# A change to a kernel

A Trainium2 kernel in raw Bass. Each change is traced through the code before it is run; then its result is given, and at the end why.

## The inputs

From the reference program:

~~~python
kernel_name = 'mk_vit_tower_d1_tok_img768_r4_5d4c5c'
~~~

The reference program's inputs, by name, type and shape:

~~~text
x: float32 [16, 3, 112, 112]
L0_tok_conv1_w: float32 [64, 3, 3, 3]
L0_tok_conv1_b: float32 [64]
L0_tok_gn1_g: float32 [64]
L0_tok_gn1_b: float32 [64]
L0_tok_rconv1_w: float32 [64, 64, 3, 3]
L0_tok_rconv1_b: float32 [64]
L0_tok_gn2_g: float32 [64]
L0_tok_gn2_b: float32 [64]
L0_tok_rconv2_w: float32 [64, 64, 3, 3]
L0_tok_rconv2_b: float32 [64]
L0_tok_proj_w: float32 [192, 64, 16, 16]
L0_tok_proj_b: float32 [192]
L0_tok_row_emb: float32 [256, 192]
L0_tok_col_emb: float32 [256, 192]
L0_attn_Wqkv: float32 [192, 576]
L0_attn_bqkv: float32 [576]
L0_attn_Wproj: float32 [192, 192]
L0_attn_bproj: float32 [192]
L0_ffn_gumbel_weights: float32 [3]
L0_ffn_n1l_g: float32 [192]
L0_ffn_n1l_b: float32 [192]
L0_ffn_n1s_g: float32 [192]
L0_ffn_n1s_b: float32 [192]
L0_ffn_w_qkv: float32 [192, 576]
L0_ffn_w_proj: float32 [192, 192]
L0_ffn_b_proj: float32 [192]
L0_ffn_n2l_g: float32 [192]
L0_ffn_n2l_b: float32 [192]
L0_ffn_n2s_g: float32 [192]
L0_ffn_n2s_b: float32 [192]
L0_ffn_w_fc1: float32 [192, 768]
L0_ffn_b_fc1: float32 [768]
L0_ffn_w_fc2: float32 [768, 192]
L0_ffn_b_fc2: float32 [192]
~~~

## The kernel

This version passes the check below. Parts that the changes do not touch are left out, as marked.

~~~python
import concourse.bass as bass
from concourse import mybir
from contextlib import ExitStack
import numpy as np
F32, F16 = mybir.dt.float32, mybir.dt.float16
ALU, ACT = mybir.AluOpType, mybir.ActivationFunctionType
B, C, P, CH, E = 16, 3, 16, 64, 192
HP = 7
ROWS = B * HP
NPAT = ROWS * HP
SL, WD = 9, 18
PAD = SL * WD
HALF = 8 * P
U = 8
Q = 4
UNITS = NPAT // U
GU = 14
GROUPS = UNITS // GU
# ... lines 19 to 23 left out
WS = 64.0
EPS = 1e-5
TR = 55
DENSE = SL * P
NCH = 6
# ... lines 29 to 32 left out
class Chain:
    def __init__(self, eng, sem, base):
        self.eng, self.sem, self.at = eng, sem, base
    def did(self, ins):
        ins.then_inc(self.sem, 1)
        self.at = self.at + 1
    def wait(self):
        self.eng.wait_ge(self.sem, self.at)
def build_front(nc, a, emb, xs, ts, wrd):
    scr = nc.dram_tensor("x_planes", (12, PLANE), F16)
    wlod = nc.dram_tensor("w_lo", (128, HALF * E), F16)
    with ExitStack() as ctx:
        def sb(name, shape, dt=F32):
            return ctx.enter_context(nc.sbuf_tensor("sb_" + name, shape, dt))
        def sem(name):
            return ctx.enter_context(nc.semaphore(name))
        whi = sb("whi", [128, HALF, E], F16)
        wlo = sb("wlo", [128, 2, WCH, E], F16)
        arena = sb("arena", [128, 2, 2 * G * HALF], F16)
        g2 = arena[:, :, :].rearrange("p b (h g n) -> p b h g n", h=2, g=G)
        f32q = sb("f32q", [128, U * DENSE])
        g1f = f32q[:, 0:U * HALF].rearrange("p (g n) -> p g n", g=U)
        ghl = [sb(f"ghl_{i}", [128, 2, U * PAD], F16) for i in range(2)]
        g2f = sb("g2f", [128, U, HALF])
        im = [sb(f"im_{i}", [KC, U * PAD], F16) for i in range(2)]
        rws = sb("rws", [128, 2, 6, 128], F16)
        w1s = sb("w1s", [KC, 128], F16)
        grp = sb("grp", [128, 128])
        par = sb("par", [128, 7])
        N1, N2 = (0, 1), (2, 3)
# ... lines 63 to 84 stand in the diff
        xhl = b0[0:ROWS, n:n + 12 * 7 * PAD].rearrange("p (q n) -> p q n", q=12)
        n += 12 * 7 * PAD
        fws = b0[:, n:n + 1536].rearrange("p (h t m) -> p h t m", h=2, t=6)
# ... lines 88 to 92 left out
        zt = b0[0:12, n:n + U * PAD]
        wlst = b1[:, 0:HALF * E].rearrange("p (n e) -> p n e", n=HALF)
        stage = [f32q[:, :], b1[:, HALF * E:HALF * E + 2 * U * DENSE].bitcast(F32)]
        wv = wlo[0:TR, :, :, :].rearrange("p a b c -> p (a b c)").bitcast(F32)
        tev = [wv[:, i * U * DENSE:(i + 1) * U * DENSE].rearrange("p (e n) -> p e n", e=U) for i in range(2)]
# ... lines 98 to 104 left out
        rc = [[ctx.enter_context(nc.psum_tensor(f"rc{i}{q}", [128, 512], F32)) for q in range(2)] for i in range(2)]
        c1 = [ctx.enter_context(nc.psum_tensor(f"c1_{q}", [128, 512], F32)) for q in range(2)]
        pj = ctx.enter_context(nc.psum_tensor("pj", [128, 512], F32))
        st = ctx.enter_context(nc.psum_tensor("st", [128, 512], F32))
        s_wld, s_xld, s_wprep, s_w1s = sem("weights_loaded"), sem("x_loaded"), sem("weights_prepared"), sem("w1_placed")
        s_cst, s_xvar, s_xstd, s_xz, s_xhl, s_xch = (sem("constants"), sem("x_var"), sem("x_std"), sem("x_zeroed"),
# ... lines 111 to 120 left out
        s_c1, s_rc = sem("conv1_done"), sem("rconv_done")
        s_ms, s_st, s_rd = ([sem(f"{n}{s}") for s in (1, 2)] for n in ("moments", "group_means", "means_read"))
        s_dch, s_pch, s_sh = ([sem(f"{n}{s}") for s in (1, 2)] for n in ("dve_chain", "pool_chain", "affine"))
# ... lines 124 to 130 stand in the diff
            group(0, 0, True)
            with eng.Fori(0, (GROUPS - 1) // 2) as i:
                group(2 * i + 1, 1, False)
# ... lines 134 to 139 left out
        def _(sp):
# ... lines 141 to 145 left out
            sp.dma_start(grp[:, :], a["grp"]).then_inc(s_wld, 16)
            def load_proj(n, p):
                sp.dma_start(stage[p], a["proj"][:, bass.ds(n * (U * DENSE), U * DENSE)]).then_inc(s_pld[p], 16)
# ... lines 149 to 167 left out
            for c in range(C):
                sp.dma_start(xs.rearrange("(r w) (c n) -> r c w n", w=7, c=C)[:, c], xt[:, c]).then_inc(s_scr, 16)
# ... lines 170 to 194 left out
            sp.dma_start(wlod.ap(), b1[:, 0:HALF * E]).then_inc(s_wst, 16)
            sp.sem_inc(s_emb, 16)
            def load_chunk(g, c):
                sp.wait_ge(s_pc, (g - 1) * NCH + c + 1)
                sp.dma_start(wlo[:, c % 2, 0:CHN[c], :].rearrange("p n e -> p (n e)"),
                             wlod.ap()[:, CHS[c] * E:(CHS[c] + CHN[c]) * E]).then_inc(s_wch[c % 2], 16)
            def group(g, b, first):
                if not first:
                    sp.wait_ge(s_wst, 16)
                for j in range(GU // 2):
# ... lines 205 to 208 left out
                    if not first and j < NCH:
                        load_chunk(g, j)
                if not first:
# ... lines 212 to 252 stand in the diff
                w = wide[s]
                ch = Chain(pool, s_pch[stage_], n * 6)
                mean, sq, (t1, t2, t3, t4, t5) = mst[s][:, 0, :], mst[s][:, 1, :], (tmp[s][:, k, :] for k in range(5))
                bias, gam, bet = (wid[:, stage_, k, 0:w] for k in range(3))
                pool.wait_ge(s_rd[stage_], n + 2)
                ch.did(gp.tensor_tensor(t1, mean, mean, ALU.mult))
                ch.did(gp.tensor_tensor(t2, mean, bias, ALU.subtract))
                ch.wait()
                ch.did(gp.tensor_tensor(t3, sq, t1, ALU.subtract))
                ch.wait()
                ch.did(gp.tensor_tensor(t5, t3, half_neg[:, 0:w], ALU.pow))
                ch.wait()
                ch.did(gp.tensor_tensor(gsc[s][:, :], t5, gam, ALU.mult))
                ch.wait()
                ch.did(gp.tensor_tensor(t4, t2, gsc[s][:, :], ALU.mult))
                ch.wait()
                gp.tensor_tensor(gsh[s][:, :], bet, t4, ALU.subtract).then_inc(s_sh[stage_], 1)
# ... lines 270 to 282 left out
        def _(act):
            def fold_step(i, p, first):
                n = 2 * i + p
                for q in range(2):
                    act.wait_ge(s_fold, 2 * n + q + 1)
                    nc.scalar.activation(whi[:, :, bass.ds(n * U + q * Q, Q)].rearrange("p n e -> p e n"),
                                         rc[p][q][:, :].rearrange("p (e n) -> p e n", e=Q),
                                         ACT.Copy, scale=1.0 / WS).then_inc(s_whi, 1)
# ... lines 291 to 293 left out
                for k, bank in enumerate((c1[0], c1[1], pj)):
                    nc.scalar.activation(tev[p][:, :, 3 * P * k:3 * P * (k + 1)],
                                         bank[0:TR, 0:384].rearrange("p (e n) -> p e n", e=U),
                                         ACT.Copy, scale=1.0 / (WS * WS)).then_inc(s_tev, 1)
# ... lines 298 to 303 left out
            def gelu1(k, q, guard=True):
                act.wait_ge(s_sh[0], k + 1)
                if guard:
                    act.wait_ge(s_sp1, k - 1)
                for m in range(Q):
                    ins = nc.scalar.activation(g1f[:, q * Q + m, :], c1[q][:, m * HALF:(m + 1) * HALF], ACT.Gelu,
                                               bias=gsh[q][:, m:m + 1], scale=gsc[q][:, m:m + 1])
                ins.then_inc(s_g1, 1)
# ... lines 312 to 321 left out
            def gelu2_at(u, q, p):
                s = N2[p]
                act.wait_ge(s_sh[1], u + 1)
                act.wait_ge(s_sp2, 2 * u + q + 1)
                for m in range(Q):
                    ins = nc.scalar.activation(g2f[:, q * Q + m, :], rc[p][q][:, m * HALF:(m + 1) * HALF], ACT.Gelu,
                                               bias=gsh[s][:, q * Q + m:q * Q + m + 1],
                                               scale=gsc[s][:, q * Q + m:q * Q + m + 1])
                ins.then_inc(s_g2, 1)
# ... lines 331 to 337 left out
        def _(pe):
# ... lines 339 to 349 left out
            def run(gen, count=None):
                last = None
                for k, last in enumerate(gen):
                    if count is not None and k + 1 == count:
                        break
                return last
            def fold_step(i, p, first):
                n = 2 * i + p
                pe.wait_ge(s_psp, 2 * n + 2)
                for q in range(2):
                    if not first:
                        pe.wait_ge(s_wlo, 2 * (n - 2) + q + 1)
                    run(bands(rc[p][q][:, :], fws, ghl[p], q)).then_inc(s_fold, 1)
# ... lines 363 to 376 left out
            def conv1(q, p):
                v = im[p][:, :].rearrange("p (g r w) -> p g r w", g=U, r=SL)
                nc.tensor.matmul(c1[q][:, :], w1s[:, :], v[:, q * Q:q * Q + Q, 0:8, 0:P], start=True, stop=True)
                nc.tensor.matmul(c1[q][0:CH, :].rearrange("p (g n) -> p g n", g=Q)[:, :, 0:P], w1s[:, 0:CH],
                                 v[:, q * Q:q * Q + Q, 8, 0:P], start=True, stop=True).then_inc(s_c1, 1)
            def means(stage_, s, n, other):
# ... lines 383 to 391 stand in the diff
                    yield nc.tensor.matmul(pj[0:G, 0:E], g2[:, b, 0, :, n], whi[:, n, :], start=(n == 0), stop=False)
                    yield nc.tensor.matmul(pj[0:G, 0:E], g2[:, b, 0, :, n], wlo[:, c % 2, n - CHS[c], :], start=False, stop=False)
                    yield nc.tensor.matmul(pj[0:G, 0:E], g2[:, b, 1, :, n], whi[:, n, :], start=False, stop=(n == HALF - 1))
            def chunk_waits(g, c):
                if c == 0:
                    pe.wait_ge(s_sp2, 2 * GU * g + 2)
                    pe.wait_ge(s_pjr, g)
                pe.wait_ge(s_wch[c % 2], 16 * ((NCH // 2) * (g - 1) + c // 2 + 1))
            def emit(u, q, p, g, b, first, im_count, s_idx=None):
                k2 = not (first and p == 0)
                pe.wait_ge(s_sp1, 2 * u + q + 1)
                pe.wait_ge(s_g2, 2 * u + q + 1)
                conv = bands(rc[p][q][:, :], rws, ghl[p], q)
# ... lines 405 to 411 left out
                run(conv, 8)
                means(0, N1[q], 2 * u + q + 2, u - (q == 0) if k2 else 0)
                last = run(proj)
                if last is not None and part == 3:
                    last.then_inc(s_pj if c == NCH - 1 else s_pc, 1)
                    if c == NCH - 1:
                        pe.sem_inc(s_pc, 1)
                run(conv, 4)
                if q == 1:
# ... lines 421 to 426 stand in the diff
            def group0(g, b, first):
                def pair(u0, j, first):
# ... lines 429 to 455 left out
            for c in range(NCH):
                chunk_waits(GROUPS, c)
                last = run(project(0, CHS[c], CHS[c] + CHN[c]))
                last.then_inc(s_pj if c == NCH - 1 else s_pc, 1)
        @block.vector
        def _(dve):
# ... lines 462 to 465 left out
            v.tensor_tensor(tst32[:, TR - 1:TR], par[:, 0:1], par[:, 6:7], ALU.add).then_inc(s_wprep, 1)
            dve.wait_ge(s_wprep, 1)
            n = 1
            for src, dst in ((rst32, rws), (fst32, fws), (tst32, tws), (w1st32, w1hl)):
                hi, lo = (dst[:, k].rearrange("p a b -> p (a b)") if len(dst.shape) == 4 else dst[:, k, :] for k in range(2))
                v.tensor_scalar(hi, src, WS, None, ALU.mult).then_inc(s_wprep, 1)
                dve.wait_ge(s_wprep, n + 1)
                v.scalar_tensor_tensor(lo, src, WS, hi, ALU.mult, ALU.subtract).then_inc(s_wprep, 1)
                n += 2
            assert n == W1_READY == W_READY
            def proj_split(i, p, first):
# ... lines 477 to 482 left out
                v.tensor_scalar(hi, src, WS, None, ALU.mult).then_inc(s_psp, 1)
                dve.wait_ge(s_psp, 2 * n + 1)
                v.scalar_tensor_tensor(lo, src, WS, hi, ALU.mult, ALU.subtract).then_inc(s_psp, 1)
# ... lines 486 to 501 left out
            for k in range(21):
                ins = v.bn_aggr(xmv[:, k, :], x6[:, k, :])
            ins.then_inc(s_xhl, 1)
            dve.wait_ge(s_xhl, 1)
            v.tensor_scalar(xsd[:, 0, :], xmv[:, :, 1], 256.0 / 255.0, None, ALU.mult).then_inc(s_xvar, 1)
# ... lines 507 to 513 left out
            v.tensor_scalar(xsd[:, 2, :], xsd[:, 1, :], 1e-6, float(P) ** 0.5, ALU.add, ALU.mult).then_inc(s_xvar, 1)
# ... lines 515 to 517 left out
            for k in range(21):
                t = xt[:, k // 7, k % 7, :]
                v.tensor_scalar(t, t, xmv[:, k, 0:1], xsd[:, 0, k:k + 1], ALU.subtract, ALU.mult).then_inc(s_xch, 1)
# ... lines 521 to 523 left out
            for q in range(6):
                c, pr = q // 2, q % 2
                src = xt[:, c].rearrange("p w (r k j) -> p w r k j", k=2, j=P)[:, :, :, pr, :]
# ... lines 527 to 529 left out
                dve.wait_ge(s_xhl, 2 * q + 2)
                v.tensor_tensor(dst[1], src, dst[0], ALU.subtract).then_inc(s_xhl, 1)
            with dve.Fori(2, FU // 2 - 1) as i:
# ... lines 533 to 540 stand in the diff
                    v.tensor_scalar(wid[:, s, k, :], one, 0.0, par[:, 3 * s + k:3 * s + k + 1], ALU.mult, ALU.add)
            v.tensor_scalar(par[:, 0:1], par[:, 0:1], WS, None, ALU.mult).then_inc(s_wid, 1)
            v.tensor_scalar(par[:, 3:4], par[:, 3:4], WS, None, ALU.mult).then_inc(s_wid, 1)
            dve.wait_ge(s_wid, 2)
            for s in range(2):
                ins = v.tensor_scalar(wid[:, s, 0, :], one, 0.0, par[:, 3 * s:3 * s + 1], ALU.mult, ALU.add)
            ins.then_inc(s_padz, 1)
# ... lines 548 to 550 left out
            v.sem_inc(s_rd[0], 1)
            v.sem_inc(s_rd[1], 1)
            v.sem_inc(s_pjr, 1)
            v.sem_inc(s_sp2, 2)
            def channel_stats(stage_, s, n0, src, at):
                for m in range(Q):
                    v.bn_stats(bn6[s][:, at + m, :], src[:, m * HALF:(m + 1) * HALF]).then_inc(s_dch[stage_], 1)
            def moments(stage_, s, n0):
                ch = Chain(dve, s_dch[stage_], n0)
# ... lines 560 to 574 stand in the diff
                hi, lo = (ghl[p][:, h, :].rearrange("p (g r w) -> p g r w", g=U, r=SL)[:, q * Q:q * Q + Q, :, 1:17]
                          for h in range(2))
                parts = ((slice(0, 128), slice(1, 8), slice(1, 8)), (slice(0, 64), slice(8, 9), slice(0, 1)),
                         (slice(64, 128), slice(0, 1), slice(0, 1)))
                for half, to, at in parts:
                    ins = v.tensor_copy(hi[half, :, to, :], src[half, :, at, :])
                ins.then_inc(s_sp1h, 1)
                dve.wait_ge(s_sp1h, k + 1)
                for half, to, at in parts:
                    ins = v.tensor_tensor(lo[half, :, to, :], src[half, :, at, :], hi[half, :, to, :], ALU.subtract)
                ins.then_inc(s_sp1, 1)
            def split2(k, q, buf, slot):
                dve.wait_ge(s_g2, k + 5)
                src = g2f[:, q * Q:q * Q + Q, :]
# ... lines 589 to 591 left out
                v.tensor_tensor(lo, src, hi, ALU.subtract).then_inc(s_sp2, 1)
            def group(g, b, first):
                def slot(u, q, p, j, head, first):
                    k = 2 * u + q
# ... lines 596 to 602 stand in the diff
                            channel_stats(1, N2[p], None, rc[p][0], 0)
                        else:
                            channel_stats(1, N2[1 - p], None, rc[1 - p][1], Q)
# ... lines 606 to 612 stand in the diff
                               (2 * GU + 2 * p + q - 3) * Q if old else j * U * 2 + (2 * p + q - 3) * Q)
                    if q == 0 and n2:
                        read_means(1, N2[1 - p], u - 1)
# ... lines 616 to 624 left out
            def tokens(g):
                dve.wait_ge(s_pj, g + 2)
                dve.wait_ge(s_emb, 16 * g + 16)
                v.tensor_scalar(tok[:, :], pj[0:G, 0:E], 1.0 / WS, None, ALU.mult).then_inc(s_pjr, 1)
            dve.wait_ge(s_c1, 2)
            channel_stats(0, 0, None, c1[0], 0)
# ... lines 631 to 637 stand in the diff
            group(0, 0, True)
            dve.wait_ge(s_wst, 16)
            with dve.Fori(0, (GROUPS - 1) // 2) as i:
                group(2 * i + 1, 1, False)
                tokens(2 * i)
                group(2 * i + 2, 0, False)
                tokens(2 * i + 1)
# ... lines 645 to 659 stand in the diff
                            d = py - ky + 1
# ... lines 661 to 676 stand in the diff
NT = 8
TI = HP * HP
NH, HS = 12, 16
HID = 4 * E
HC = E // 2
HT = NH // 2
NTOK = NT * 128
LOWEST = float(np.finfo(np.float32).min)
def build_tail(nc, a, emb, xs, wrd, out):
    with ExitStack() as ctx:
        def sb(name, shape, dt=F32):
            return ctx.enter_context(nc.sbuf_tensor("tl_" + name, shape, dt))
        def sem(name):
            return ctx.enter_context(nc.semaphore("t_" + name))
        ident = sb("ident", [128, 128])
        ones = sb("ones", [1, 128])
# ... lines 693 to 697 left out
        wr = sb("wr", [HC, 2, C * P * P + 1])
        wrT = sb("wrT", [128, 6, E])
        brow = sb("brow", [1, 5, E])
# ... lines 701 to 704 left out
        xst = sb("xst", [128, NT, C * P * P])
# ... lines 706 to 709 left out
        st6 = sb("st6", [128, NT, 6])
        mv = sb("mv", [128, NT, 2])
# ... lines 712 to 717 stand in the diff
        pr = [sb(f"pr{i}", [128, NH, 64]) for i in range(2)]
        mx = [sb(f"mx{i}", [128, NH]) for i in range(2)]
# ... lines 720 to 722 left out
        y = sb("y", [128, E])
        yT = sb("yT", [HC, 2, 128])
# ... lines 725 to 731 stand in the diff
        w2 = sb("w2", [128, 6, E])
        w2v = sb("w2v", [128, 3, 6, E])
        gw = sb("gw", [128, 3])
        hid = [big[:, i * 3072:(i + 1) * 3072].rearrange("p (j n) -> p j n", j=6) for i in range(2)]
        bank = [ctx.enter_context(nc.psum_tensor(f"bank{i}", [128, 512], F32)) for i in range(8)]
# ... lines 737 to 740 left out
        wprep = sem("wprep")
        wrt_p, wrt_c = sem("wrT_psum"), sem("wrT_copied")
        AX = mybir.AxisListType
# ... lines 744 to 750 stand in the diff
        y_p, y_c, yt_p, yt_c, o_p, o_c = (sem("y_psum"), sem("y_done"), sem("yT_psum"), sem("yT_copied"),
                                          sem("o_psum"), sem("o_added"))
        h_p, h_c, m_p, m_c = sem("hid_psum"), sem("hid_gelu"), sem("mlp_psum"), sem("mlp_added")
        block = ctx.enter_context(nc.Block())
        @block.sync
        def _(sp):
# ... lines 757 to 759 left out
            sp.dma_start(wr[:, :, :], wrd.rearrange("(e p) n -> p e n", e=2)).then_inc(d_tl, 16)
# ... lines 761 to 763 left out
            ld(brow[:, 1:3, :], a["brow"])
# ... lines 765 to 797 left out
        def _(pool):
            nc.gpsimd.memset(khalf[:, :], -0.5).then_inc(zer, 1)
            nc.gpsimd.memset(ones[:, :], 1.0).then_inc(zer, 1)
# ... lines 801 to 803 left out
            nc.gpsimd.memset(vt[:, :, :, :], 0.0).then_inc(vz, 1)
# ... lines 805 to 807 left out
            def kblocks(at, t):
# ... lines 809 to 812 left out
                for i in range(2):
                    for k in range(2):
                        src = qkT[:, 2 + k, t * 128 + 64 * i:t * 128 + 64 * i + TI]
                        ins = nc.gpsimd.tensor_tensor(
                            kb[n % 2][:, i, k, :, :], src.unsqueeze(1).broadcast_to((HC, HT, TI)),
                            hmask[:, :].unsqueeze(2).broadcast_to((HC, HT, TI)), ALU.mult)
                ins.then_inc(kb_r, 1)
# ... lines 820 to 832 left out
        def _(act):
# ... lines 834 to 888 left out
            act.wait_ge(vz, 1)
# ... lines 890 to 904 left out
        def _(pe):
            mm = nc.tensor.matmul
# ... lines 907 to 932 left out
            for t in range(NT):
# ... lines 934 to 936 left out
                if t >= 4:
                    pe.wait_ge(tk_c, t - 3)
# ... lines 939 to 943 left out
            def transposed(n, m):
                for t in range(NT):
                    pe.wait_ge(ln_x[m], t + 1)
                    if t >= 4:
                        pe.wait_ge(ln_tc, 2 * (n * NT + t - 4) + 2)
                    for k in range(2):
                        last = nc.tensor.transpose(bank[t % 4][0:HC, k * 128:(k + 1) * 128],
                                                   xn[:, t, k * HC:(k + 1) * HC], ident[:, :])
                    last.then_inc(ln_tp, 1)
            def attention(at, n_tc):
                w = wqkv[at]
                pe.wait_ge(ln_tc, n_tc)
                for m in range(4):
                    for hf in range(2):
# ... lines 958 to 960 left out
                        for k in range(2):
                            last = mm(bank[4 + n % 4][0:HC, :], w[:, k, m * HC:(m + 1) * HC],
                                      xT[:, k, 512 * hf:512 * hf + 512], start=(k == 0), stop=(k == 1))
                        last.then_inc(qk_p, 1)
# ... lines 965 to 983 stand in the diff
                    pe.wait_ge(kb_r, n + 1)
                    if n >= 2:
                        pe.wait_ge(sc_r, n - 1)
                    for k in range(2):
                        for i in range(2):
                            last = mm(bank[2 * (n % 2) + k][64 * i:64 * i + 64, 0:HT * TI],
# ... lines 990 to 996 left out
                for t in range(NT + 1):
# ... lines 998 to 1016 left out
                    if t < NT:
                        for j in range(HT):
                            if j % 4 == 0:
                                pe.wait_ge(pt_c, 2 * n + j // 4 + 1)
                            for i in range(2):
                                last = mm(bank[6][64 * i:64 * i + 64, j * 2 * HS:(j + 1) * 2 * HS],
                                          pT[:, j, 64 * i:64 * i + 64], vt[:, 2 * t + i, j, :], start=True, stop=True)
                        last.then_inc(y_p, 1)
                    if t >= 1:
                        pe.wait_ge(yt_c, n)
                        small = at == 1 and t - 1 >= NT // 2
                        wp = wpr[at + small]
                        o = bank[7][:, 256:256 + E]
                        mm(o, ones[:, :], brow[:, 1 + at + small, :], start=True, stop=False)
                        for k in range(2):
# ... lines 1032 to 1038 stand in the diff
            attention(1, 4 * NT)
            transposed(2, 3)
            pe.wait_ge(ln_tc, 6 * NT)
            keep = (E, E, E // 2, E // 3)
            def hidden(v):
                for j in range(6):
# ... lines 1045 to 1047 left out
                    ks = [(k, min(HC, keep[v] - HC * k)) for k in range(2) if keep[v] > HC * k]
                    for x, (k, c) in enumerate(ks):
                        last = mm(bank[n % 4][:, :], w1[0:c, k, j * 128:(j + 1) * 128],
                                  xT[0:c, k, 512 * (v > 0):512 * (v > 0) + 512], start=(x == 0), stop=(x == len(ks) - 1))
                    last.then_inc(h_p, 1)
            def second(v):
                pe.wait_ge(h_c, 6 * v + 6)
                w = keep[v]
                for t in range(4):
# ... lines 1057 to 1061 left out
                    for j in range(6):
                        rhs = w2[:, j, :] if v == 0 else w2v[:, v - 1, j, 0:w]
                        last = mm(o[:, 0:w], hid[v % 2][:, j, t * 128:(t + 1) * 128], rhs, start=False,
# ... lines 1065 to 1072 left out
        def _(dve):
            v = nc.vector
            count = [0]
            def link(ins):
# ... lines 1077 to 1082 stand in the diff
                v.tensor_scalar(ve[:, t:t + 1], mv[:, t, 1:2], EPS, None, ALU.add).then_inc(ln_v[n], 1)
            def normed(n, t, x, dst):
                dve.wait_ge(ln_r[n], t + 1)
                v.tensor_scalar(dst[:, t, :], x[:, t, :], mv[:, t, 0:1], rs[:, t:t + 1], ALU.subtract,
                                ALU.mult).then_inc(ln_x[n], 1)
            dve.wait_ge(d_w, 16 * NW)
            dve.wait_ge(wrt_p, 4)
            v.tensor_tensor(brow[:, 0, :], bank[3][0:1, 0:E], pjb[:, :], ALU.add).then_inc(wprep, 1)
            def token(t):
                dve.wait_ge(tk_p, t + 1)
                v.tensor_tensor(h[:, t, :], bank[4 + t % 4][:, 0:E], embt[:, t, :], ALU.add).then_inc(tk_c, 1)
                dve.wait_ge(tk_c, t + 1)
# ... lines 1095 to 1098 left out
            for k in range(NT // 2):
                dve.wait_ge(d_x[k], 64 + 64 * (k == NT // 2 - 1))
                tiles = embt[:, 2 * k:2 * k + 2, :]
                for m in range(2):
                    link(v.tensor_tensor(tiles, tiles, pos[:, m, :].unsqueeze(1).broadcast_to((128, 2, E)), ALU.add))
                for t in (2 * k, 2 * k + 1):
# ... lines 1105 to 1110 stand in the diff
            for i, c in enumerate((E, E // 2, E // 3)):
                link(v.tensor_scalar(mrow[:, 0:c], mrow[:, 0:c], gw[0:1, i:i + 1], None, ALU.add))
            link(v.tensor_tensor(brow[:, 3, :], brow[:, 2, :], mrow[:, :], ALU.mult))
            link(v.tensor_tensor(brow2[:, 1, :], brow2[:, 0, :], mrow[:, :], ALU.mult))
            link(v.tensor_scalar(wpr[2][:, :, :], wpr[1][:, :, :], gw[0:HC, 0:1], None, ALU.mult))
            for i, c in ((1, HC), (2, E // 3)):
                link(v.scalar_tensor_tensor(wpr[2][0:c, 0, 0:c], wpr[1][0:c, 0, 0:c], gw[0:c, i:i + 1],
                                            wpr[2][0:c, 0, 0:c], ALU.mult, ALU.add))
            v.sem_inc(prp, 1)
            def attention(at, x):
                def soft(t):
# ... lines 1122 to 1128 left out
                    if at == 0:
                        for k in range(2):
                            ins = v.tensor_tensor(p[:, heads[k], 0:TI], src[k],
# ... lines 1132 to 1134 left out
                    for k in range(2):
                        ins = v.tensor_reduce(m[:, heads[k]], src[k], AX.X, ALU.max)
                    link(ins)
                    for k in range(2):
                        ins = v.tensor_tensor(p[:, heads[k], 0:TI], src[k],
                                              m[:, heads[k]].unsqueeze(2).broadcast_to((128, HT, TI)), ALU.subtract)
                    ins.then_inc(sc_r, 1)
                soft(0)
                soft(1)
                for t in range(NT + 1):
# ... lines 1145 to 1152 left out
                    if t < NT:
                        dve.wait_ge(y_p, n + 1)
                        dve.wait_ge(dch, count[0])
                        v.tensor_tensor(y[:, :].rearrange("p (a b) -> p a b", a=NH),
                                        bank[6][:, 0:E].rearrange("p (a b) -> p a b", a=NH),
                                        ri[n % 2][:, :].unsqueeze(2).broadcast_to((128, NH, HS)), ALU.mult).then_inc(y_c, 1)
                    if t >= 1:
                        dve.wait_ge(o_p, n)
                        v.tensor_tensor(x[:, t - 1, :], x[:, t - 1, :], bank[7][:, 256:256 + E], ALU.add).then_inc(o_c, 1)
                        dve.wait_ge(o_c, n)
                        norms(at, t - 1)
            def norms(at, t):
# ... lines 1165 to 1173 left out
                else:
                    if t < NT:
                        variance(3, t, x2)
                    if 1 <= t <= NT:
                        normed(3, t - 1, x2, xn)
                        ins = v.tensor_tensor(h[:, t - 1, :], h[:, t - 1, :], x2[:, t - 1, :], ALU.add)
                        if t == NT:
                            link(ins)
# ... lines 1182 to 1187 stand in the diff
                for t in range(4):
                    dve.wait_ge(m_p, t + 1 if half == 0 else 12 + t + 1)
                    n = 4 * half + t
                    v.tensor_tensor(h[:, n, :], h[:, n, :], bank[4 + t][:, 0:E], ALU.add).then_inc(m_c, 1)
def build_program(nc, a, out):
    emb = nc.dram_tensor("scratch_emb", (NPAT, E), F32).ap()
    xs = nc.dram_tensor("scratch_x", (NPAT, C * P * P), F32).ap()
    ts = nc.dram_tensor("scratch_fold", (E, TR, SL * P), F32).ap()
    wrd = nc.dram_tensor("scratch_residual", (E, C * P * P + 1), F32).ap()
    build_front(nc, a, emb, xs, ts, wrd)
    build_tail(nc, a, emb, xs, wrd, out)
def layout(inp):
# ... lines 1200 to 1213 left out
    for half in range(2):
# ... lines 1215 to 1235 left out
    cm[:, :TI] = np.where(np.tril(np.ones((TI, TI), bool)), 0.0, LOWEST)
    o["causal"] = cm.reshape(128, TI)
    vocab = tokp["row_emb"].shape[0]
    at = []
# ... lines 1240 to 1243 left out
    pos = np.zeros((2, 64, 2, E), tokp["row_emb"].dtype)
    for r in range(HP):
        for c in range(HP):
            pos[:, r * HP + c, 0], pos[:, r * HP + c, 1] = tokp["row_emb"][at[r]], tokp["col_emb"][at[c]]
    o["pos"] = pos.reshape(128, 2, E)
# ... lines 1249 to 1255 stand in the diff
    o["lnp"] = np.stack(ln, 1).reshape(2, HC, 8).transpose(1, 0, 2)
    o["w1"], o["w2"] = f["w_fc1"], f["w_fc2"]
    o["b1"] = f["b_fc1"].reshape(6, 128).T
    o["b2"] = f["b_fc2"][None]
    o["gw"] = np.tile(f["gumbel_weights"], (128, 1))
    o["brow"] = np.stack([inp["L0_attn_bproj"], f["b_proj"]])[None]
# ... lines 1262 to 1277 left out
~~~

## The check

Each version is built for the chip and then run in the instruction-level simulator with its race detector on. The run must end, and the outputs must be finite and agree with the reference within bounds. A version can fail by a data race, a semaphore race, a deadlock, NaN or inf, wrong values, a read of memory that it has not written, or a refusal by the build. The simulator fills memory that was never written with NaN and refuses most reads of bytes that still belong to an earlier tile.

## Change 1, to the kernel above

~~~diff
--- before.py
+++ after.py
@@ -63,22 +63,23 @@
         wide = (Q, Q, U, U)
         bn6 = [sb(f"bn6_{s}", [128, w, 6]) for s, w in enumerate(wide)]
         ms = [sb(f"ms_{s}", [128, 2, w, 2]) for s, w in enumerate(wide)]
+        msq = [sb(f"msq_{s}", [128, w, 2]) for s, w in enumerate(wide)]
         mst = [sb(f"mst_{s}", [128, 2, w]) for s, w in enumerate(wide)]
         tmp = [sb(f"tmp_{s}", [128, 5, w]) for s, w in enumerate(wide)]
         gsc = [sb(f"gsc_{s}", [128, w]) for s, w in enumerate(wide)]
         gsh = [sb(f"gsh_{s}", [128, w]) for s, w in enumerate(wide)]
         wid = sb("wid", [128, 2, 3, U])
-        eps = sb("eps", [128, 2, U])
+        zeros = sb("zeros", [128, U])
         half_neg = sb("half_neg", [128, U])
         half_pos = sb("half_pos", [128, 21])
         tok = sb("tok", [G, E])
         COL = TR // C * DENSE
         b1f = arena[0:E // 2, 1, :].bitcast(F32)
-        tc_ = [b1f[:, i * 2 * COL:(i + 1) * 2 * COL].rearrange("p (e t n) -> p e t n", e=2, n=DENSE) for i in range(2)]
-        n = 4 * COL
-        wr = b1f[:, n:n + 2 * (C * P * P + 1)].rearrange("p (e n) -> p e n", e=2)
-        n += 2 * (C * P * P + 1)
-        tbias = b1f[:, n:n + 2 * DENSE].rearrange("p (e n) -> p e n", e=2)
+        NTC = 5
+        tc_ = [b1f[:, i * COL:(i + 1) * COL].rearrange("p (t n) -> p t n", n=DENSE) for i in range(NTC)]
+        tbias = b1f[:, NTC * COL:NTC * COL + 2 * DENSE].rearrange("p (e n) -> p e n", e=2)
+        WR = C * P * P
+        wr = [f32q[0:E // 2, 0:WR + 1], g2f[0:E // 2, :, :].rearrange("p a b -> p (a b)")[:, 0:WR + 1]]
         b0, b1 = arena[:, 0, :], arena[:, 1, :]
         n = 2 * C * 7 * 256
         xt = b0[0:ROWS, 0:n].bitcast(F32).rearrange("p (c w n) -> p c w n", c=C, w=7)
@@ -124,7 +125,7 @@
         s_g1, s_sp1h, s_sp1 = sem("gelu1_done"), sem("split1_hi"), sem("split1_done")
         s_g2, s_sp2h, s_sp2 = sem("gelu2_done"), sem("split2_hi"), sem("split2_done")
         s_pc, s_pj, s_pjr, s_emb = sem("chunk_used"), sem("projected"), sem("tokens_out"), sem("emb_stored")
-        s_tc, s_tb = [sem(f"fold_colour{i}") for i in range(2)], sem("fold_bias")
+        s_tc, s_tb = [sem(f"fold_colour{i}") for i in range(NTC)], sem("fold_bias")
         s_tcd, s_wz, s_wr = sem("colour_summed"), sem("wr_sums"), sem("wr_stored")
         block = ctx.enter_context(nc.Block())
         def over_groups(eng, group):
@@ -212,41 +213,44 @@
                     sp.wait_ge(s_pjr, g + 1)
                     sp.dma_start(emb[bass.ds((g - 1) * G, G), :], tok[:, :]).then_inc(s_emb, 16)
             over_groups(sp, group)
-            def load_colour(c):
-                for e in range(2):
-                    for half in range(2):
-                        n = 27 * half + 9 * c
-                        sp.dma_start(tc_[c % 2][:, e, 9 * half:9 * half + 9, :].rearrange("p t n -> p (t n)"),
-                                     ts[e * (E // 2):(e + 1) * (E // 2), n:n + 9, :].rearrange("e t n -> e (t n)")
-                                     ).then_inc(s_tc[c % 2], 16)
+            def load_colour(m):
+                c, e = m // 2, m % 2
+                for half in range(2):
+                    n = 27 * half + 9 * c
+                    sp.dma_start(tc_[m % NTC][:, 9 * half:9 * half + 9, :].rearrange("p t n -> p (t n)"),
+                                 ts[e * (E // 2):(e + 1) * (E // 2), n:n + 9, :].rearrange("e t n -> e (t n)")
+                                 ).then_inc(s_tc[m % NTC], 16)
             sp.wait_ge(s_ts[0], 16 * (FU // 2))
             sp.wait_ge(s_ts[1], 16 * (FU // 2))
             load_chunk(GROUPS, 0)
             load_chunk(GROUPS, 1)
             for e in range(2):
                 sp.dma_start(tbias[:, e, :], ts[e * (E // 2):(e + 1) * (E // 2), TR - 1, :]).then_inc(s_tb, 16)
-            load_colour(0)
-            load_colour(1)
-            for c in range(2, NCH):
+            for m in range(4):
+                load_colour(m)
+            load_chunk(GROUPS, 2)
+            load_colour(4)
+            load_chunk(GROUPS, 3)
+            sp.wait_ge(s_tcd, 1)
+            load_colour(5)
+            for c in range(4, NCH):
                 load_chunk(GROUPS, c)
-            sp.wait_ge(s_tcd, 1)
-            load_colour(2)
             sp.wait_ge(s_tcd, C)
-            sp.dma_start(wrd.rearrange("(e p) n -> p e n", e=2), wr).then_inc(s_wr, 16)
+            for e in range(2):
+                sp.dma_start(wrd[e * (E // 2):(e + 1) * (E // 2), :], wr[e]).then_inc(s_wr, 16)
             sp.wait_ge(s_pjr, GROUPS + 1)
             sp.dma_start(emb[(GROUPS - 1) * G:NPAT, :], tok[:, :]).then_inc(s_emb, 16)
             sp.wait_ge(s_emb, 16 * GROUPS + 16)
-            sp.wait_ge(s_wr, 16)
+            sp.wait_ge(s_wr, 32)
         @block.gpsimd
         def _(pool):
             gp = nc.gpsimd
             gp.memset(half_neg[:, :], -0.5).then_inc(s_cst, 1)
             gp.memset(half_pos[:, :], 0.5).then_inc(s_cst, 1)
-            gp.memset(eps[:, 0, :], 0.0).then_inc(s_cst, 1)
-            gp.memset(eps[:, 1, :], EPS * WS * WS).then_inc(s_cst, 1)
+            gp.memset(zeros[:, :], 0.0).then_inc(s_cst, 1)
             gp.memset(zt, 0.0).then_inc(s_zero, 1)
             gp.memset(xhl.bitcast(F32), 0.0).then_inc(s_xz, 1)
-            pool.wait_ge(s_cst, 4)
+            pool.wait_ge(s_cst, 3)
             pool.wait_ge(s_xvar, 1)
             gp.tensor_tensor(xsd[:, 1, :], xsd[:, 0, :], half_pos[0:ROWS, :], ALU.pow).then_inc(s_xstd, 1)
             def norm(stage_, s, n):
@@ -383,9 +387,8 @@
                 pe.wait_ge(s_ms[stage_], n + 1)
                 pe.wait_ge(s_rd[stage_], n + 1)
                 pe.wait_ge(s_rd[1 - stage_], other + 1)
-                for k in range(2):
-                    last = nc.tensor.matmul(st[:, 0:2 * wide[s]], grp[:, :], ms[s][:, :, :, k], start=(k == 0), stop=(k == 1))
-                last.then_inc(s_st[stage_], 1)
+                nc.tensor.matmul(st[:, 0:4 * wide[s]], grp[:, :], ms[s][:, :, :, :].rearrange("p a b k -> p (a b k)"),
+                                 start=True, stop=True).then_inc(s_st[stage_], 1)
             def project(b, n0, n1):
                 for n in range(n0, n1):
                     c = max(k for k in range(NCH) if CHS[k] <= n)
@@ -421,6 +424,7 @@
                     pe.wait_ge(s_im[p], im_count)
                 pe.wait_ge(s_g1, 2 * u + q + 2)
                 conv1(1 - q, 1 - p if q == 0 else p)
+                run(conv, 3)
                 if q == 0 and k2:
                     means(1, N2[1 - p], u - 1, 2 * u + q + 3)
                 run(conv).then_inc(s_rc, 1)
@@ -533,8 +537,8 @@
                 fold_pair(i)
             for p in range(2):
                 w_lo(FU // 2 - 1, p)
-            one = eps[:, 0, :]
-            dve.wait_ge(s_cst, 4)
+            one = zeros[:, :]
+            dve.wait_ge(s_cst, 3)
             for s in range(2):
                 v.tensor_scalar(wid[:, s, 0, :], one, 0.0, par[:, 3 * s:3 * s + 1], ALU.mult, ALU.add)
                 for k in (1, 2):
@@ -560,15 +564,15 @@
                 ch.wait()
                 b6 = bn6[s][:, :, :].rearrange("p g (e k) -> p g e k", e=2)
                 ch.did(v.tensor_scalar(ms[s][:, 0, :, :], b6[:, :, :, 1], par[:, 3 * stage_:3 * stage_ + 1], None, ALU.add))
+                ch.did(v.tensor_scalar(ms[s][:, 1, :, :], b6[:, :, :, 2], 2.0 / HALF, EPS * WS * WS, ALU.mult, ALU.add))
+                dve.wait_ge(s_dch[stage_], ch.at - 1)
+                ch.did(v.tensor_tensor(msq[s][:, :, :], ms[s][:, 0, :, :], ms[s][:, 0, :, :], ALU.mult))
                 ch.wait()
-                ch.did(v.tensor_tensor(ms[s][:, 1, :, :], ms[s][:, 0, :, :], ms[s][:, 0, :, :], ALU.mult))
-                ch.wait()
-                v.scalar_tensor_tensor(ms[s][:, 1, :, :], b6[:, :, :, 2], 2.0 / HALF, ms[s][:, 1, :, :], ALU.mult,
-                                       ALU.add).then_inc(s_ms[stage_], 1)
+                v.tensor_tensor(ms[s][:, 1, :, :], ms[s][:, 1, :, :], msq[s][:, :, :], ALU.add).then_inc(s_ms[stage_], 1)
             def read_means(stage_, s, n):
                 dve.wait_ge(s_st[stage_], n + 1)
-                v.tensor_tensor(mst[s][:, :, :], st[:, 0:2 * wide[s]].rearrange("p (a b) -> p a b", a=2),
-                                eps[:, :, 0:wide[s]], ALU.add).then_inc(s_rd[stage_], 1)
+                v.tensor_reduce(mst[s][:, :, :], st[:, 0:4 * wide[s]].rearrange("p (a b k) -> p a b k", a=2, k=2),
+                                mybir.AxisListType.X, ALU.add).then_inc(s_rd[stage_], 1)
             def split1(k, q, p):
                 dve.wait_ge(s_g1, k + 1)
                 src = g1f[:, q * Q:q * Q + Q, :].rearrange("p g (r w) -> p g r w", w=P)
@@ -596,7 +600,7 @@
                     n2 = not (first and p == 0 and q == 0)
                     dve.wait_ge(s_c1, k + 4)
                     channel_stats(0, N1[q], None, c1[q], 0)
-                    moments(0, N1[q], 6 * (k + 2) + 4)
+                    moments(0, N1[q], 7 * (k + 2) + 4)
                     if n2:
                         dve.wait_ge(s_rc, k)
                         if q == 1:
@@ -606,7 +610,7 @@
                     read_means(0, N1[q], k + 2)
                     split1(k + 1, 1 - q, p if q == 0 else 1 - p)
                     if q == 0 and n2:
-                        moments(1, N2[1 - p], 10 * (u - 1) + 8)
+                        moments(1, N2[1 - p], 11 * (u - 1) + 8)
                     if not (first and p == 0) and not (first and p == 1 and q == 0):
                         old = head and 2 * p + q < 3
                         split2(k - 3, 1 - q, 1 - b if old else b,
@@ -631,7 +635,7 @@
             moments(0, 0, 4)
             dve.wait_ge(s_c1, 3)
             channel_stats(0, 1, None, c1[1], 0)
-            moments(0, 1, 10)
+            moments(0, 1, 11)
             read_means(0, 0, 0)
             read_means(0, 1, 1)
             split1(0, 0, 0)
@@ -645,15 +649,17 @@
             K = 2 * UNITS
             dve.wait_ge(s_rc, K)
             channel_stats(1, N2[1], None, rc[1][1], Q)
-            moments(1, N2[1], 10 * (UNITS - 1) + 8)
+            moments(1, N2[1], 11 * (UNITS - 1) + 8)
             read_means(1, N2[1], UNITS - 1)
             for k in (K - 3, K - 2, K - 1):
                 split2(k, k % 2, 0, (2 * GU + k - K) * Q)
             dve.wait_ge(s_pj, GROUPS)
-            v.memset(wr, 0.0).then_inc(s_wz, 1)
-            n = 1
+            for e in range(2):
+                v.memset(wr[e], 0.0).then_inc(s_wz, 1)
+            n = 2
             for c in range(C):
-                dve.wait_ge(s_tc[c % 2], 16 * 4 * (c // 2 + 1))
+                for m in (2 * c, 2 * c + 1):
+                    dve.wait_ge(s_tc[m % NTC], 32 * (m // NTC + 1))
                 for ky in range(3):
                     for kx in range(3):
                         for py in range(2):
@@ -661,16 +667,17 @@
                             half, off = (0, (d + 1) // 2) if d % 2 else (1, d // 2)
                             lo, hi = max(0, kx - 1), min(P, P + kx - 1)
                             for e in range(2):
-                                T = tc_[c % 2][:, e].rearrange("p t (s x) -> p t s x", x=P)
-                                o = wr[:, e, c * P * P:(c + 1) * P * P].rearrange("p (r k x) -> p r k x", k=2, x=P)
+                                T = tc_[(2 * c + e) % NTC].rearrange("p t (s x) -> p t s x", x=P)
+                                o = wr[e][:, c * P * P:(c + 1) * P * P].rearrange("p (r k x) -> p r k x", k=2, x=P)
                                 o = o[:, :, py, lo:hi]
-                                dve.wait_ge(s_wz, max(1, n - 1))
+                                dve.wait_ge(s_wz, n - 1)
                                 v.tensor_tensor(o, o, T[:, 9 * half + 3 * ky + kx, off:off + 8, lo - kx + 1:hi - kx + 1],
                                                 ALU.add).then_inc(s_wz, 1)
                                 n += 1
                 if c == 0:
                     dve.wait_ge(s_tb, 32)
-                    v.tensor_reduce(wr[:, :, C * P * P:], tbias[:, :, :].unsqueeze(2), mybir.AxisListType.X, ALU.add)
+                    for e in range(2):
+                        v.tensor_reduce(wr[e][:, WR:WR + 1], tbias[:, e, :], mybir.AxisListType.X, ALU.add)
                 dve.wait_ge(s_wz, n)
                 v.sem_inc(s_tcd, 1)
             tokens(GROUPS - 1)
@@ -712,6 +719,7 @@
         ve = sb("ve", [128, NT])
         rs = sb("rs", [128, NT])
         xT = sb("xT", [HC, 2, NTOK])
+        xTs = sb("xTs", [HC, 2, NTOK])
         qkT = big[0:HC, 6144:6144 + 4 * NTOK].rearrange("p (m n) -> p m n", m=4)
         vt = big[:, 10240:10240 + 2 * NT * E].rearrange("p (i j n) -> p i j n", j=HT, n=2 * HS)
         kb = [sb(f"kb{i}", [HC, 2, 2, HT, TI]) for i in range(2)]
@@ -725,7 +733,7 @@
         wqkv = [sb(f"wqkv{i}", [HC, 2, 3 * E]) for i in range(2)]
         wpr = [sb(f"wpr{i}", [HC, 2, E]) for i in range(3)]
         qb = sb("qb", [HC, 4])
-        vb = sb("vb", [1, E])
+        vb = sb("vb", [HC, 2])
         lnp = sb("lnp", [HC, 2, 8])
         w1 = sb("w1", [HC, 2, HID])
         b1 = sb("b1", [128, 6])
@@ -744,7 +752,8 @@
         xt_p, xt_c, tk_p, tk_c = sem("xT_psum"), sem("xT_copied"), sem("tok_psum"), sem("tok_done")
         ln_v, ln_r, ln_x = ([sem(f"{n}{k}") for k in range(4)] for n in ("ln_var", "ln_rstd", "ln_x"))
         ln_tp, ln_tc = sem("ln_t_psum"), sem("ln_t_copied")
-        vz, prp = sem("values_zeroed"), sem("gated_weights")
+        vz, prp, xch = sem("values_zeroed"), sem("gated_weights"), sem("images_exchanged")
+        vbp, vbd = sem("value_bias_psum"), sem("value_bias_added")
         qk_p, qk_c, v_p, v_c = sem("qk_psum"), sem("qk_copied"), sem("v_psum"), sem("v_copied")
         kb_r, sc_p, sc_r, ex, pt_p, pt_c = (sem("kblocks"), sem("scores"), sem("scores_shifted"), sem("exp"),
                                            sem("pT_psum"), sem("pT_copied"))
@@ -965,19 +974,12 @@
                 for i in range(NT):
                     if i >= 4:
                         pe.wait_ge(v_c, 3 * (NT * at + i - 3))
-                    o = bank[i % 4][:, 0:E]
-                    for k in range(2):
-                        last = mm(o, xT[:, k, i * 128:(i + 1) * 128], w[:, k, 2 * E:3 * E], start=(k == 0),
-                                  stop=(at == 1 and k == 1))
-                    if at == 0:
-                        last = mm(o, ones[:, :], vb[:, :], start=False, stop=True)
-                    for s in range(2):
-                        o = bank[i % 4][64 * s:64 * s + 64, E:2 * E]
+                    if i == 0:
+                        pe.wait_ge(xch, at + 1)
+                    for m, x in enumerate((xT, xTs)):
                         for k in range(2):
-                            last = mm(o, xT[:, k, i * 128 + 64 * (1 - s):i * 128 + 64 * (1 - s) + 64],
-                                      w[:, k, 2 * E:3 * E], start=(k == 0), stop=(at == 1 and k == 1))
-                        if at == 0:
-                            last = mm(o, ones[:, 0:64], vb[:, :], start=False, stop=True)
+                            last = mm(bank[i % 4][:, m * E:(m + 1) * E], x[:, k, i * 128:(i + 1) * 128],
+                                      w[:, k, 2 * E:3 * E], start=(k == 0), stop=(k == 1))
                     last.then_inc(v_p, 1)
                 def scores(t):
                     n = at * NT + t
@@ -1032,7 +1034,12 @@
                             last = mm(o, yT[:, k, :], wp[:, k, :], start=False, stop=(k == 1))
                         last.then_inc(o_p, 1)
             pe.wait_ge(d_wb, 16 * NWB)
+            pe.wait_ge(tk_c, NT)
+            for k in range(2):
+                last = mm(bank[7][0:1, 0:E], vb[:, k:k + 1], wpr[0][:, k, :], start=(k == 0), stop=(k == 1))
+            last.then_inc(vbp, 1)
             transposed(0, 0)
+            pe.wait_ge(vbd, 1)
             attention(0, 2 * NT)
             transposed(1, 2)
             pe.wait_ge(prp, 1)
@@ -1077,6 +1084,12 @@
                 count[0] += 1
                 ins.then_inc(dch, 1)
                 dve.wait_ge(dch, count[0])
+            def exchange(at):
+                dve.wait_ge(ln_tc, 2 * NT * (at + 1))
+                a4, b4 = (t[:, :, :].rearrange("p k (t i n) -> p (k t) i n", i=2, n=64) for t in (xTs, xT))
+                for i in range(2):
+                    ins = v.tensor_copy(a4[:, :, i, :], b4[:, :, 1 - i, :])
+                ins.then_inc(xch, 1)
             def variance(n, t, x):
                 link(v.bn_stats(st6[:, t, :], x[:, t, :]))
                 link(v.bn_aggr(mv[:, t, :], st6[:, t, :]))
@@ -1105,6 +1118,9 @@
                     token(t)
             normed(0, NT - 1, h, xn)
             dve.wait_ge(d_wb, 16 * NWB)
+            dve.wait_ge(vbp, 1)
+            v.tensor_tensor(brow[:, 1, :], brow[:, 1, :], bank[7][0:1, 0:E], ALU.add).then_inc(vbd, 1)
+            exchange(0)
             for i in range(3):
                 v.tensor_scalar(w2v[:, i, :, :], w2[:, :, :], gw[:, i:i + 1], None, ALU.mult)
             link(v.memset(mrow[:, :], 0.0))
@@ -1182,6 +1198,7 @@
             attention(0, h)
             norms(0, NT)
             norms(0, NT + 1)
+            exchange(1)
             attention(1, x2)
             norms(1, NT)
             for half in range(2):
@@ -1249,7 +1266,7 @@
     o["proj_b"] = tokp["proj_b"][None]
     o["wqkv1"], o["wproj1"] = inp["L0_attn_Wqkv"], inp["L0_attn_Wproj"]
     o["qkb"] = inp["L0_attn_bqkv"][:2 * E].reshape(4, HC).T
-    o["vb"] = inp["L0_attn_bqkv"][2 * E:][None]
+    o["vb"] = inp["L0_attn_bqkv"][2 * E:].reshape(2, HC).T
     f = {k[7:]: v for k, v in inp.items() if k.startswith("L0_ffn_")}
     o["wqkv2"], o["wproj2"] = f["w_qkv"], f["w_proj"]
     ln = [f[k] for k in ("n1l_g", "n1l_b", "n1s_g", "n1s_b", "n2l_g", "n2l_b", "n2s_g", "n2s_b")]
~~~

### Trace

1. Hunks in order.
 - Front buffers: `msq` is added, `eps` becomes `zeros`, and `tc_` becomes five slots. `wr` moves out of the arena into `f32q` and `g2f`.
 - `s_tc` becomes five semaphores. SP's `load_colour(m)` loads half a colour; chunks and colours interleave; two `wrd` stores follow.
 - Pool: `s_cst` now reaches 3.
 - PE: `means` becomes one matmul of 4w columns into `st`; `run(conv, 3)` is inserted in `emit`.
 - DVE: `moments`, `read_means`, the chain bases (7 and 11) and the `wr` sums on `s_wz`.
 - Tail: `xTs`, `vb` as [96, 2], semaphores `xch`, `vbp`, `vbd`, the value matmuls, a bias product in bank 7, `exchange`, and the host layout of `vb`.

2. Arena space. `COL` = 18·144 = 2592 floats, so five slots take 12960, and `tbias` ends at 13248. With G = 112 patches per group, `b1f` has 112·128 = 14336 floats. It fits. `wr[e]` needs 769 floats; `g2f` offers 1024 and `f32q` 1152·8. Tail growth is 8192 bytes for `xTs` less 760 for `vb`; the size of `big` is left out, so that total cannot be formed.

3. Moments counts. Stage 0: four `bn_stats`, then three `ch.did`, giving 7 per call; the bases 4, 11 and `7 * (k + 2) + 4` (18 at k=0) agree. Stage 1: 8+3 = 11, first base 8, last `11 * (UNITS - 1) + 8` = 1075. With base n0, the first `did` reaches n0+1 and the second n0+2; `wait_ge(..., ch.at - 1)` waits for n0+1, hence the mean write has landed before `msq` squares it. `ch.wait()` at n0+3 covers both inputs of the last add. The early write of `ms[s][:, 1]` could meet PE's prior read, but `read_means` for that `s` already waited on `s_st`. Closed.

4. Is the arithmetic unchanged? The old code summed k=0,1 in PSUM and added EPS·WS² afterwards. Now both columns stay separate, the reduce adds them, and the constant enters each of the two halves of every channel. The group weights average a constant over halves and channels to itself, because the same weights had to turn two half-means into one mean. The matmul has 4w = 16 or 32 columns in one bank, and the reduce has one PSUM input and innermost axis k. The values agree.

5. Could `run(conv, 3)` exhaust `conv`, leaving `run(conv)` with None? Calls of 8 and 4 precede it, so 15 are spent. `rws` is `[128, 2, 6, 128]`: six taps, with three hi/lo products, suggest 18. The body of `bands` is left out; the former final call already needed more than 12 in multiples of six. Three remain, and `rc`, `st` and `c1` are separate banks.

6. SP order at the end. UNITS = 98, GROUPS = 7. `load_chunk(7, 1)` waits for `s_pc` 38; the colour loads into arena half 1 are gated, as before, by `s_pjr` 7 at the end of SP's group 6. Chunk 2 needs the first final project chunk, which needs all split2 work and `s_pjr`; DVE reaches both before the colours. `s_tcd` 1 needs m=0, m=1 and `tbias`, all issued earlier. Then m=5 reuses slot 0, after DVE has read it. The waits are 32 for m=0..4 and 64 for m=5, and the second pair on `s_tc[0]` is issued only after `s_tcd` 1. Chunk order 0..5 keeps the `s_wch` counts. No cycle.

7. `s_wz`: two memsets give 1 and 2. The first add waits for 1, the next (e=1, n=3) for 2, the third (e=0, n=4) for 3, which is the first add's increment. The final wait equals 2 plus all adds. The two bias reduces carry no increment, but later DVE instructions with increments follow in c=1,2 before `s_tcd` 3; the Trainium skill states that VectorE's queue is strict FIFO. Column 768 is outside the adds and lands after its memset.

8. Does anything still use `f32q` or `g2f` when the memsets run? `g2f`: `split2(195)` waits for `s_g2` 200, the last gelu2, and its own reads precede the memset on the same queue. `f32q` holds `g1f`, and look-ahead runs past the end: `read_means(0, N1[q], k + 2)` at k=194 enables `gelu1(196)`, writing floats 0..511, inside `wr[0]`. Is that ordered? The ACT loop order is partly left out, but the last unit's gelu2 needs `s_sh[1]` 98, from means made after the loop. The look-ahead gelu1 belongs to the loop, so it is earlier on ACT's FIFO, and `s_g2` 200 covers it. `split1(196)` reads that half earlier on DVE. The suspicion closes on the printed evidence.

9. `zeros` is [128, 8], all 0.0, matching the `wid` use; three memsets match both printed waits for 3. Two `wrd` stores of [96, 769] match `s_wr` 32.

10. Bias in the tail. Softmax rows sum to one after `ri`, so adding vb to the values equals adding vb·Wproj to the output bias. `vb[p,k]` = b[96k+p] pairs with `wpr[0][:, k, :]`. The matmul is [96,1]ᵀ·[96,192] into bank 7, row 0. Tokens 3 and 7 used bank 7, and `tk_c` 8 shows them read. DVE waits for `vbp`, updates `brow[:, 1, :]`, and PE waits for `vbd` before `attention(0)`; slot 1 serves only at=0. Token work does not need the transposes, so PE waiting earlier closes no loop. The load lines of `vb` are left out; PE waits `d_wb` first, as before.

11. Exchange. `ln_tc` rises by two per tile: 16 for the first, 32 for the second, equal to PE's own waits. All `ln_x[0]` increments precede `exchange(0)`; `norms(0, NT + 1)` precedes `exchange(1)`. The view merges k (step 1024) and t (step 128, count 8) exactly, giving [96,16,64]. Old rows 64s came from columns 64(1−s); `xTs` holds that swap. Overwriting `xTs` at 32 follows PE's `attention(0)`, since the second transposes come later in PE order. Rewriting `xT` depends on later DVE norms. PE waits `xch` at+1 once, before i=0. The two column ranges end at 384, and the first group is complete before the second starts.

12. The riskiest new access is the memset of `wr[0]` over `g1f` against look-ahead `gelu1(196)`; `dve.wait_ge(s_g2, k + 5)` at k=195 closes it through ACT's order. No fault was found; the forecast is a pass, with residual risk in unseen ACT and space lines.

Verdict before the run: it passes the check (chance of passing: 83 in 100).

### Result

The version failed with a data race.

~~~text
RaceCondition: Single-core race (core 0)
WRITE(sb_g2f) without proper synchronization with prior op READ(sb_g2f) which is DVE instruction #4831, but this WRITE is only synchronized with DVE instructions through #4830.
Prior Instruction I-8421 : DVE TensorTensor wait:S[split2_hi]>=196 out=[dt.float16@sb_arena_set+28160:[[57344, 128], [1, 512]]] in=[dt.float32@sb_g2f_set+512:[[1024, 128], [1, 512]], dt.float16@sb_arena_set+13824:[[57344, 128], [1, 512]]] op=AluOpType.subtract  update:S[split2_done]++1
Current Instruction I-8424 : DVE Memset out=[dt.float32@sb_g2f_set:[[1024, 96], [1, 769]]] mode=Const constant=0  update:S[wr_sums]++1
~~~

## Trying a fix

The message names the DVE `TensorTensor` subtract that ends `split2(195)`: it reads `sb_g2f` at offset 512 and increments `split2_done`. The current `Memset` writes 769 floats from offset 0 over 96 partitions of `sb_g2f`, so it is `v.memset(wr[e], 0.0)` with e=1, and floats 512..768 overlap. DVE has waited for `split2_hi` 196, which covers instruction 4830, but not for 4831. `dve.wait_ge(s_pj, GROUPS)` concerns an earlier projection, and queue order alone does not prove completion. The change set this off by placing `wr[1]` in `g2f`. A repair must order the `wr[1]` memset after that subtract. `s_sp2` starts with 2 and gains one per `split2`, k=0..195, giving K + 2 = 198, the count `chunk_waits(GROUPS, 0)` uses. One wait before the loop also covers earlier DVE reads of `f32q`.

~~~diff
--- before.py
+++ after.py
@@ -655,4 +655,5 @@
                 split2(k, k % 2, 0, (2 * GU + k - K) * Q)
             dve.wait_ge(s_pj, GROUPS)
+            dve.wait_ge(s_sp2, K + 2)
             for e in range(2):
                 v.memset(wr[e], 0.0).then_inc(s_wz, 1)
~~~

The wait for 198 is met only by the increment of the last subtract, so both memsets follow its read. All increments come from DVE instructions already issued, so no cycle arises, and PE relies on the same count. No buffer or semaphore is added. The `s_wz` sums, colour slots and both stores recount cleanly; the remaining risk is a second fault in the tail, whose exchange and bias product ran after the failing point. Chance of passing: 85 in 100.

The patched version passed the check.

The pass confirms that a wait for 198 orders the reported subtract before the `wr[1]` memset, and that no second fault shows in the tail; the patched version was not run on a chip. The patch cures the fault and keeps the whole change. The message shows that the `f32q` readers, which come before instruction 4830, were already covered, so the pass does not test the new wait on them.

## Why change 1 failed

The deciding rule is the message's: a later DVE memset needs a wait or an explicit drain that covers an earlier DVE read of those bytes. Before the change `wr` lay in the arena's second half, where the `s_pj` wait showed PE finished with it.

A chip would likely be unharmed (not run): the same-engine hazard measured on the Trainium skill's VectorE page is read-after-write, not this write-after-read, and the `wr[0]` memset stands between.

The trace in hindsight. Step 8 reached the right buffer and closed it wrongly: "its own reads precede the memset on the same queue". Queue order was taken as completion without a semaphore. The code itself shows that DVE waits on its own results, as in `dve.wait_ge(s_sp1h, k + 1)` and throughout `moments`. Listing the waits between the last `split2` and the memset gives only `s_pj`, whose value 7 does not depend on `split2(195)`.

The same step dismissed `split1(196)` by the same reasoning; it is covered only because later DVE waits reach past it. Step 12 then ranked `wr[0]` against `gelu1(196)` as the riskiest access, and passed over `wr[1]`.

Step 2 gives `f32q` as 1152·8 floats per partition; `U * DENSE` is 1152 in all, which still holds 769.

To carry over. When a DVE instruction overwrites storage that it does not itself read and that DVE has just read, find an explicit drain or a semaphore wait that covers the last reader, through its own increment or that of a later compute instruction on that engine; in raw Bass the checker does not accept program order on DVE for it.
